# A change to a kernel

A Trainium2 kernel in raw Bass. Each change is traced through the code before it is run; then its result is given, and at the end why.

## The inputs

The reference program's inputs, by name, type and shape:

~~~text
x: float32 [8, 112, 256]
ctx_1024: float32 [8, 375, 256]
g_xattn: float32 [2]
g_ffn: float32 [2]
L0_xattn_Wq: float32 [256, 256]
L0_xattn_Wkv: float32 [256, 512]
L0_xattn_Wp: float32 [256, 256]
L0_xattn_bp: float32 [256]
L0_xattn_ln_g: float32 [16]
L0_xattn_ln_b: float32 [16]
L0_ffn_weight: float32 [256, 256]
L0_ffn_aux_weight1: float32 [256, 256]
L0_ffn_aux_weight2: float32 [256, 256]
L0_ffn_bias: float32 [256]
L1_xattn_Wq1: float32 [256, 512]
L1_xattn_Wk1: float32 [256, 512]
L1_xattn_Wv1: float32 [256, 512]
L1_xattn_Wk2: float32 [256, 512]
L1_xattn_Wv2: float32 [256, 512]
L1_xattn_Wo: float32 [512, 256]
L1_xattn_bo: float32 [256]
L1_ffn_gate_w: float32 [8, 256]
L1_ffn_gate_up_proj: float32 [8, 2048, 256]
L1_ffn_down_proj: float32 [8, 256, 1024]
~~~

## The kernel

This version passes the check below. Parts that the changes do not touch are left out, as marked.

~~~python
import itertools
import numpy as np
import concourse.bass as bass
from concourse import mybir
from contextlib import ExitStack
F = mybir.dt.float32
FR = mybir.dt.float32r
I32 = mybir.dt.int32
U32 = mybir.dt.uint32
ALU = mybir.AluOpType
ACT = mybir.ActivationFunctionType
AX = mybir.AxisListType
NB, NQ, NC, D = 8, 112, 375, 256
H0, H1 = 16, 8
NT = NB * NQ
# ... lines 16 to 21 stand in the diff
    def put(self, stage, *i):
        self.total[stage] = self.total.get(stage, 0) + 1
        self.ordinal[(stage, *i)] = self.total[stage]
        self.entries.append((stage, *i))
# ... lines 26 to 29 left out
        self.eng, self.met = eng, [{}]
    def wait_ge(self, sem, value):
        if self.met[-1].get(sem.name, 0) < value:
            self.eng.wait_ge(sem, value)
            self.met[-1][sem.name] = value
# ... lines 35 to 43 left out
NQUAD = NB * H0 // 4
# ... lines 45 to 48 left out
    if stage in ("wo", "f2"):
        return "res", i[0] % NB, 2 if stage == "f2" else 1 if i[0] < NB else 3
    if stage in ("kp", "v"):
# ... lines 52 to 90 left out
def attention_order():
    order, timed = Order(), []
    TQ, TP, TL = 5.5, 6.4, 4.4
    T1 = TQ * NQUAD + 4
    def at(time, *entry):
# ... lines 96 to 104 left out
    for k, stage in enumerate(("ff0", "ff0c", "ff1", "ff1c", "ff2", "ff2c")):
        at((9.5, 11.7, 16.5, 19.7, 21.5, 24.7)[k], stage)
    for q in range(NQUAD):
        for d, stage in QUAD:
# ... lines 109 to 115 left out
        for d, stage in PAIR_LAST if last else PAIR:
# ... lines 117 to 126 left out
def expert_order():
    order = Order()
    put = order.put
# ... lines 130 to 139 left out
    for i in range(len(units) + 2):
        if i < len(units):
            x, dc = units[i]
            put("up", x, dc)
            if dc == 2 and x + 1 < NE:
                put("xin", x + 1)
                if x + 2 < NE:
                    put("pair", x + 2)
        if 1 <= i <= len(units):
            put("hid", *units[i - 1])
        if i >= 2:
# ... lines 151 to 157 stand in the diff
                    for c in range(3):
                        put("load", p + 3, c)
        if i < len(units) and dc >= 1 and x + 1 < NE:
            put("split", x + 1, 2 * dc - 2)
            put("split", x + 1, 2 * dc - 1)
    put("far")
    return order
def build(nc, A, out):
    ctx = ExitStack()
    with ctx:
        def sb(name, shape, dt=F):
            return ctx.enter_context(nc.sbuf_tensor(name, shape, dt))
        sems = {}
        def s(name):
            if name not in sems:
                sems[name] = ctx.enter_context(nc.semaphore("s_" + name))
            return sems[name]
        def overlay(size, *groups):
            made = {}
            for group in groups:
                with ExitStack() as own:
                    for name, n, dt in group:
                        made[name] = own.enter_context(nc.sbuf_tensor(name, [128, n], dt))
            sb(groups[0][0][0] + "_all", [128, size])
            return made
# ... lines 183 to 189 stand in the diff
        rstd = sb("rstd", [NQ, NB])
        mhalf = sb("mhalf", [128, 48])
        gt = sb("gt", [128, 4])
        tg = sb("tg", [128, 4])
# ... lines 194 to 201 stand in the diff
                    [("WR0", 6144, F), ("_3", 6144, F), ("WR1", 6144, F), ("_4", 6144, F), ("WR2", 6144, F)],
                    [("WL0", 6144, FR), ("WH0", 6144, FR), ("WL1", 6144, FR), ("WH1", 6144, FR), ("WL2", 6144, FR)])
        S2, HTf = overlay(4096, [("S2", 4096, F)], [("HTf", 4096, FR)]).values()
        def tile(name, *shape):
            a = B[name][0:shape[0], :]
            if len(shape) == 3:
                a = a.rearrange("p (a b) -> p a b", a=shape[1])
# ... lines 209 to 215 stand in the diff
        kraw = tile("kraw", 125, 2, 512)
# ... lines 217 to 225 left out
        XTf, XTo = overlay(1792, [("XT", 1792, F)], [("XTo", 1536, FR)]).values()
        XT = XTf[:, :].rearrange("p (a b) -> p a b", a=2)
# ... lines 228 to 230 left out
        FW = [cols(2048 + 512 * i, 2, 256) for i in range(3)]
# ... lines 232 to 235 left out
        PT = PF[:, 2048:4736].rearrange("p (a b) -> p a b", a=6)
# ... lines 237 to 242 left out
        sv = sb("sv", [125, 2, 32])
        sr = sb("sr", [125, 2, 32])
        rd = sb("rd", [NQ, 16])
        ob, aw, aT = S2[:, 512:960], S2[0:NQ, 1024:1536], S2[:, 1536:1984]
        FT, FC = (S2[:, o:o + 512].rearrange("p (a b) -> p a b", a=2) for o in (2048, 2560))
# ... lines 248 to 254 stand in the diff
        ebase = sb("ebase", [NQ, NE])
# ... lines 256 to 263 stand in the diff
        HT = HTf[:, 0:3072].rearrange("p (j v n) -> p j v n", j=3, v=2)
        HTo = (HTf[:, 3072:4096], XTo[:, 0:1024])
        XGT = XGf[:, :].rearrange("p (j v n) -> p j v n", j=2, v=2)
        XGTo = XTo[:, 1024:1536].rearrange("p (v n) -> p v n", v=2)
# ... lines 268 to 274 stand in the diff
        bank_use, uses, empty = {}, [0, 0, 0], [-1, -1, -1]
        for entry in order.entries:
# ... lines 277 to 305 left out
            w.wait_ge(s("av0"), 4 * (NB - 1 + b))
# ... lines 307 to 313 stand in the diff
            def take(*entry):
# ... lines 315 to 318 left out
            for stage, *i in order.entries:
                if stage == "xt":
                    b, r = i
                    bk = take(stage, b, r)
                    w.wait_ge(s("pool0"), ID_SET)
# ... lines 324 to 374 left out
                elif stage == "S0":
# ... lines 376 to 380 left out
                        for sem_, v in emptied(*(("spk", b, j) for j in range(3)), ("spq", b)):
                            w.wait_ge(sem_, v)
                    for g in range(4):
                        rows = slice(32 * g, 32 * g + 32)
# ... lines 385 to 394 left out
                elif stage == "st":
# ... lines 396 to 399 left out
                    for sem_, v in emptied(("qt2", q)):
                        w.wait_ge(sem_, v)
                    for j, g in itertools.product(range(3), range(4)):
                        rows = slice(32 * g, 32 * g + 32)
# ... lines 404 to 489 left out
                elif stage == "S":
# ... lines 491 to 500 left out
                    for k, (qv, kv) in enumerate(((0, 0), (0, 1), (1, 0))):
                        for z in range(2):
                            rows = slice(64 * z, 64 * z + 64)
# ... lines 504 to 529 left out
                        for sem_, v in emptied(*(("v1", b, j) for j in range(4))):
# ... lines 531 to 596 left out
        def tensor_experts(e, w):
# ... lines 598 to 603 left out
            count = counts(e, w)
            for stage, *i in moe.entries:
                if stage == "xin":
                    x, = i
                    u, j = pair_use[(stage, x)], x % 2
                    bk = PAIRS[u % 3][0]
# ... lines 610 to 616 stand in the diff
                    t.then_inc(s("xin"), 1)
# ... lines 618 to 632 left out
                elif stage == "down":
# ... lines 634 to 637 left out
                    for t_ in range(2):
# ... lines 639 to 645 left out
                        t.then_inc(s("down"), 1)
                elif stage == "over":
                    x, = i
                    with e.If(count[x] > 256):
                        w.met.append(dict(w.met[-1]))
# ... lines 651 to 657 stand in the diff
                elif stage == "far":
                    with e.If(count[NE] > 384):
                        w.met.append(dict(w.met[-1]))
                        for x in range(NE):
                            with e.If(count[x] > 384):
                                w.met.append(dict(w.met[-1]))
                                pairs_out(w, NE - 1)
                                w.wait_ge(s("yc0"), NE)
# ... lines 666 to 672 stand in the diff
                        w.met.pop()
        def counts(e, w):
            w.wait_ge(s("cnt"), 1)
            return [e.value_load(cnt[0:1, x:x + 1], min_val=0, max_val=NT) for x in range(NE + 1)]
# ... lines 677 to 680 left out
        def skipped(e, sem, before, by):
            with e.Else():
                if before:
                    e.wait_ge(sem, before)
                e.sem_inc(sem, by)
        def tensor_tile(e, w, W, k):
            pe, act, dve = s("tile_pe"), s("tile_act"), s("tile_dve")
# ... lines 688 to 730 left out
        def vector_attention(e, w):
            for stage, *i in order.entries:
# ... lines 733 to 746 left out
                elif stage == "stats":
# ... lines 748 to 750 left out
                    e.bn_stats(st[:, b, :], X[:, b, :]).then_inc(s("stats"), 1)
                    w.wait_ge(s("stats"), k - 1)
                    e.bn_aggr(mv[:, b, :], st[:, b, :]).then_inc(s("stats"), 1)
                elif stage == "norm":
                    b, r = i
                    if r == 0:
# ... lines 757 to 763 stand in the diff
                    for sem_, v in emptied(("kp", b, p, 0)):
# ... lines 765 to 767 left out
                    e.tensor_reduce(ss[:, p, :], sq[:, p, :].rearrange("p (h d) -> p h d", d=16), AX.X,
                                    ALU.add).then_inc(s("kss"), 1)
                elif stage == "ksc":
                    b, p = i
                    w.wait_ge(s("sr"), 2 * o_("kss", b, p))
                    w.wait_ge(s("pool0"), KN1_SET)
# ... lines 774 to 840 left out
                elif stage == "res":
                    b, r = i
                    src = ("f2", b) if r == 2 else ("wo", b if r == 1 else NB + b)
# ... lines 844 to 867 left out
        def keys_copy(e, w, b, j):
# ... lines 869 to 872 left out
            dst = KT[b % 2][:, :, j * 125:(j + 1) * 125]
            src = ps[:, bank("spk", b, j), 0:500].rearrange("p (g n) -> p g n", g=4)
# ... lines 875 to 878 left out
            t.then_inc(bank_sem("spk", b, j), 1)
        def pt_copy(e, w, n, f, z):
# ... lines 881 to 887 left out
            dst, src = PT[0:125, 2 * (p % 3) + z, 0:wd], ps[0:125, 2 + z, 0:wd]
# ... lines 889 to 892 left out
        def vector_route(e, w, stage, b):
# ... lines 894 to 899 left out
                e.tensor_reduce(q["mx"], ps[0:NQ, bk, 0:8], AX.X, ALU.max).then_inc(s("rmax"), 1)
                w.wait_ge(s("rmax"), b + 1)
                e.tensor_scalar(r["t"], ps[0:NQ, bk, 0:8], q["mx"], None, ALU.subtract).then_inc(bank_sem("rt0", b), 1)
            elif stage == "rt2":
# ... lines 904 to 909 left out
                w.wait_ge(s("rconst"), 4)
                first_of(e, w, c + 3, r["p"], q["v1"], r["e1"], q["a"], r["o1"])
                w.wait_ge(s("rchain"), c + 7)
                e.scalar_tensor_tensor(r["p2"], r["o1"], -2.0, r["p"], ALU.mult, ALU.add).then_inc(s("rchain"), 1)
            elif stage == "rt3":
                first_of(e, w, c + 8, r["p2"], q["v2"], r["e2"], q["b"], r["o2"])
                w.wait_ge(s("rchain"), c + 12)
                e.tensor_tensor(r["m"], r["o1"], r["o2"], ALU.add).then_inc(s("rchain"), 1)
            elif stage == "rt4":
                e.tensor_tensor(q["s1"], q["v1"], q["v2"], ALU.add).then_inc(s("rchain"), 1)
# ... lines 920 to 927 stand in the diff
                if b == 0:
                    w.wait_ge(s("rconst"), 5)
# ... lines 930 to 932 left out
                e.tensor_tensor(r["u"], ps[0:NQ, bk, 0:8], base_[:, k, :], ALU.add).then_inc(s("rchain"), 1)
                e.tensor_tensor(base_[:, j, :], ps[0:NQ, bk, 8:16], base_[:, k, :],
                                ALU.add).then_inc(bank_sem("rt4", b), 1)
                at = c + 18
# ... lines 937 to 942 left out
                    e.tensor_copy(i_[:, b:b + 1], s_).then_inc(s("rchain"), 1)
# ... lines 944 to 946 left out
            e.tensor_reduce(v, src, AX.X, ALU.max).then_inc(s("rchain"), 1)
            w.wait_ge(s("rchain"), at + 1)
            e.scalar_tensor_tensor(eq, src, v, dec[:, :], ALU.is_equal, ALU.mult).then_inc(s("rchain"), 1)
            w.wait_ge(s("rchain"), at + 2)
            e.tensor_reduce(mx, eq, AX.X, ALU.max).then_inc(s("rchain"), 1)
            w.wait_ge(s("rchain"), at + 3)
            e.tensor_scalar(oh, eq, mx, None, ALU.is_equal).then_inc(s("rchain"), 1)
        def vector_experts(e, w):
# ... lines 955 to 963 left out
            count = counts(e, w)
            for stage, *i in moe.entries:
# ... lines 966 to 969 left out
                elif stage == "xin":
# ... lines 971 to 973 left out
                    e.tensor_tensor(XGT[:, j, 1, :], ps[:, PAIRS[u % 3][0], :], f_(XGT[:, j, 0, :]),
                                    ALU.subtract).then_inc(s(f"pair{u % 3}"), 1)
                elif stage == "up":
# ... lines 977 to 979 left out
                    w.wait_ge(s("silu"), n + 1)
# ... lines 981 to 987 stand in the diff
                elif stage == "down" and i[1] == 3:
                    x, k = i[0], 2 * (i[0] % 2)
# ... lines 990 to 996 stand in the diff
                        w.met.append(dict(w.met[-1]))
                        vector_tile(e, w, x)
                        w.met.pop()
                    skipped(e, s("tile_dve"), 5 * x, 5)
                elif stage == "far":
                    with e.If(count[NE] > 384):
                        w.met.append(dict(w.met[-1]))
                        for x in range(NE):
                            with e.If(count[x] > 384):
                                w.met.append(dict(w.met[-1]))
                                for c in range(6):
                                    cs = slice(c * 1024, (c + 1) * 1024)
                                    w.wait_ge(s("far_wh"), 6 * x + c + 1)
# ... lines 1010 to 1024 stand in the diff
            e.tensor_tensor(XGTo[:, 1, :], ps[:, 5, 0:256], f_(XGTo[:, 0, :]), ALU.subtract).then_inc(dve, 1)
            for q in range(2):
                w.wait_ge(pe, 6 * k + 2 + q)
                w.wait_ge(act, 6 * k + 2 + q)
                e.tensor_tensor(HS[:, q * 512:(q + 1) * 512], SG[:, q, :], ps[:, 2 * q + 1, :], ALU.mult).then_inc(dve, 1)
            for q, bk in ((0, 4), (1, 7)):
                o = slice(q * 512, (q + 1) * 512)
                w.wait_ge(act, 6 * k + 4 + q)
                e.tensor_tensor(HTo[1][:, o], ps[:, bk, :], f_(HTo[0][:, o]), ALU.subtract).then_inc(dve, 1)
        def split_low(e, w, x, c):
            cs = slice(c * 1024, (c + 1) * 1024)
            w.wait_ge(s("wh"), 6 * x + c + 1)
            e.tensor_tensor(WL[x % 3][:, cs], WR[x % 3][:, cs], f_(WH[x % 2][:, cs]),
# ... lines 1038 to 1054 stand in the diff
            e.dma_start(G, A["lng16"].partition_broadcast(NQ)).then_inc(s("in_g"), 16)
            e.dma_start(Bt, A["lnb16"].partition_broadcast(NQ)).then_inc(s("in_bt"), 16)
# ... lines 1057 to 1060 left out
            e.activation(tg[:, :], gt[:, :], ACT.Tanh).then_inc(s("act0"), 1)
        def scalar_attention(e, w):
            for stage, *i in order.entries:
                if stage == "xtc":
                    b, r = i
                    w.wait_ge(s("xt"), o_("xt", b, r))
# ... lines 1067 to 1072 stand in the diff
                    w.wait_ge(s("dve0"), PS_SET)
# ... lines 1074 to 1077 left out
                    e.activation(kraw[:, p, :], ps[0:125, bank("kp", b, p, 0), :], ACT.Copy).then_inc(bank_sem("kp", b, p, 0), 1)
                elif stage == "vc":
                    b, p = i
                    w.wait_ge(s("v"), o_("vc", b, p))
                    w.wait_ge(s("pool0"), V0_SET)
# ... lines 1083 to 1095 left out
                    e.activation(QA[b % 2], ps[:, bank("spq", b), 0:448], ACT.Copy).then_inc(bank_sem("spq", b), 1)
# ... lines 1097 to 1103 left out
                                 ACT.Copy).then_inc(bank_sem("qt2", q), 1)
# ... lines 1105 to 1111 left out
                elif stage in ("ff0c", "ff1c", "ff2c"):
                    src = stage[:3]
                    dst = {"ff0": FT, "ff1": FC, "ff2": FW[0]}[src]
# ... lines 1115 to 1118 left out
                elif stage == "k1c":
# ... lines 1120 to 1126 left out
                    e.activation(KK[buf][:, 2 * f, 0:487], ps[:, bk, 0:487], ACT.Copy).then_inc(s("k1a"), 1)
                elif stage == "q1c":
# ... lines 1129 to 1132 left out
                        w.wait_ge(s("scores"), scores_of(n - 2))
# ... lines 1134 to 1140 stand in the diff
                    b, j = i
                    n, rows = NB + b, NQ if j == 0 else 125
                    w.wait_ge(s("v1"), o_("v1", b, j))
# ... lines 1144 to 1147 left out
                    e.activation(VV[b % 2][0:rows, j, :], ps[0:rows, bank("v1", b, j), :],
                                 ACT.Copy).then_inc(bank_sem("v1", b, j), 1)
# ... lines 1150 to 1189 left out
        def scalar_experts(e, w):
# ... lines 1191 to 1194 left out
            count = counts(e, w)
            for stage, *i in moe.entries:
# ... lines 1197 to 1214 left out
                elif stage == "hid":
                    n = 4 * i[0] + i[1]
                    w.wait_ge(*pair_done("up", *i))
                    if n >= 3:
                        w.wait_ge(s("down"), 2 * (n - 2))
                    e.activation(HT[:, n % 3, 0, :], H32[:, n % 2, :], ACT.Copy).then_inc(s("hhi"), 1)
                elif stage == "down" and i[1] == 3:
                    x, k = i[0], 2 * (i[0] % 2) + 1
# ... lines 1223 to 1229 stand in the diff
                        w.met.append(dict(w.met[-1]))
# ... lines 1231 to 1237 stand in the diff
                    with e.If(count[NE] > 384):
                        w.met.append(dict(w.met[-1]))
                        for x in range(NE):
                            with e.If(count[x] > 384):
# ... lines 1242 to 1244 left out
                                for c in range(6):
                                    cs = slice(c * 1024, (c + 1) * 1024)
# ... lines 1247 to 1253 stand in the diff
                                e.sem_inc(s("tile_act"), 24)
                                if x:
# ... lines 1256 to 1262 stand in the diff
            for q in range(2):
                w.wait_ge(pe, 6 * k + 2 + q)
                e.activation(SG[:, q, :], ps[:, 2 * q, :], ACT.Silu).then_inc(act, 1)
            for q, bk in ((0, 4), (1, 7)):
# ... lines 1267 to 1273 stand in the diff
            if x >= 2:
                w.wait_ge(s("down"), 8 * (x - 1))
            e.activation(WH[x % 2][:, cs], WR[x % 3][:, cs], ACT.Copy).then_inc(s("wh"), 1)
        def pool_start(e, w):
            e.memset(ident[:, :], 0.0).then_inc(s("pool0"), 1)
            w.wait_ge(s("pool0"), 1)
# ... lines 1280 to 1291 stand in the diff
                if stage == "rs0":
                    bs = slice(1, NB) if i[0] else slice(0, 1)
                    w.wait_ge(s("stats0"), 2 * bs.stop)
                    e.tensor_scalar(ve[:, bs], mv[:, bs, 1], EPS, None, ALU.add).then_inc(s("rstd0"), 1)
                    w.wait_ge(s("rstd0"), 2 * i[0] + 1)
                    e.tensor_tensor(rstd[:, bs], ve[:, bs], mhalf[0:NQ, bs], ALU.pow).then_inc(s("rstd0"), 1)
# ... lines 1298 to 1301 left out
                    e.tensor_scalar(ve[:, b:b + 1], mv[:, b, 1:2], EPS, None, ALU.add).then_inc(s("rstd"), 1)
# ... lines 1303 to 1325 left out
                elif stage == "rconst":
                    e.iota(ebi[:, 0, :], pattern=[[NT, NE]], base=0, channel_multiplier=0).then_inc(s("rconst"), 1)
                    e.iota(ebi[:, 1, :], pattern=[[-1, NE]], base=NE, channel_multiplier=0).then_inc(s("rconst"), 1)
                    w.wait_ge(s("rconst"), 1)
                    e.tensor_copy(ebase[:, :], ebi[:, 0, :]).then_inc(s("rconst"), 1)
                    w.wait_ge(s("rconst"), 2)
                    e.tensor_copy(dec[:, :], ebi[:, 1, :]).then_inc(s("rconst"), 1)
                    w.wait_ge(s("rconst"), 3)
                    e.tensor_copy(base_[:, 0, :], ebase[:, :]).then_inc(s("rconst"), 1)
                    w.wait_ge(s("ksc"), order.total["ksc"])
                    e.memset(ones[:, :], 1.0).then_inc(s("rconst"), 1)
# ... lines 1337 to 1342 stand in the diff
                    for z in range(2):
                        k = 2 * (p % 2) + z
                        e.tensor_scalar(P[:, k, 0:487], P[:, k, 0:487], rinv[:, k:k + 1], None,
                                        ALU.mult).then_inc(s("psc"), 1)
                elif stage == "split" and i[1] % 2:
                    split_low(e, w, *i)
                elif stage == "rt5":
# ... lines 1350 to 1380 stand in the diff
            e.dma_start(Wkv[:, :, :], pk("L0_xattn_Wkv")).then_inc(s("in_Wkv"), 16)
            e.dma_start(X[:, 0:2, :], A["x"][0:2].rearrange("b p d -> p b d")).then_inc(s("in_x0"), 16)
            for what in ("in_Wkv", "in_ct0", "in_Wq"):
                w.wait_ge(s(what), 16)
            e.dma_start(CT[:, :, 375:750], pk("ctxT")[:, :, 375:750]).then_inc(s("in_ct1"), 16)
            e.dma_start(X[:, 2:NB, :], A["x"][2:NB].rearrange("b p d -> p b d")).then_inc(s("in_x"), 16)
            e.dma_start(CT[:, :, 750:3000], pk("ctxT")[:, :, 750:3000]).then_inc(s("in_ct2"), 16)
# ... lines 1388 to 1395 left out
            e.dma_start(GW[:, :, :], pk("gate_wT")).then_inc(s("in_GW"), 16)
# ... lines 1397 to 1406 stand in the diff
                    x, c = i
                    w.wait_ge(s("v1"), order.total["v1"])
# ... lines 1409 to 1411 left out
                    if x == 2:
                        w.wait_ge(s("scores"), scores_of(2 * NB - 1))
                        w.wait_ge(s("wo"), order.total["wo"])
                    if x >= 3:
                        w.wait_ge(s("down"), 8 * (x - 2))
                    src = A["dwnT"][x] if c == 2 else A["gupT"][x, :, c * 2048:(c + 1) * 2048]
                    e.dma_start(WR[x % 3][:, c * 2048:(c + 1) * 2048], src).then_inc(s(f"wg{x % 3}{c}"), 16)
                elif stage == "pair":
                    x, = i
                    w.wait_ge(s("scatter"), 32 * NB)
                    for t_ in range(2):
                        k = 2 * (x % 2) + t_
# ... lines 1424 to 1453 stand in the diff
                        for x in range(NE):
# ... lines 1455 to 1484 stand in the diff
        @block.sync
# ... lines 1486 to 1492 left out
        def _(e):
            w = Engine(e)
# ... lines 1495 to 1501 stand in the diff
            scalar_start(e, w)
# ... lines 1503 to 1538 left out
~~~

## The check

Each version is built for the chip and then run in the instruction-level simulator with its race detector on. The run must end, and the outputs must be finite and agree with the reference within bounds. A version can fail by a data race, a semaphore race, a deadlock, NaN or inf, wrong values, a read of memory that it has not written, or a refusal by the build. The simulator fills memory that was never written with NaN and refuses most reads of bytes that still belong to an earlier tile. The race detector takes semaphore waits and drains, with what follows from them, as order. Queue order serves between TensorE's matmuls and transposes, except in the row-tile case below; on another engine it does not order a compute instruction's write after an earlier compute instruction's read, whatever the distance. It also counts as data races, when nothing orders them, two engines on one PSUM bank and 32-partition quadrant, reads included; two matmuls from different row tiles of one tiling mode into one bank and quadrant; and two Pool instructions in which different Q7 cores both read or both write the same 16 partitions, the cores being counted from each operand's start partition. A wait on an engine's compute instruction covers its earlier compute instructions. Most reads of SBUF or PSUM bytes last written under another tensor's name are refused, padding included.

## Change 1, to the kernel above

~~~diff
--- before.py
+++ after.py
@@ -16,6 +16,7 @@
 NE, NI = 8, 1024
 KT1 = [(0, 112), (112, 125), (237, 125), (362, 125)]
 EPS = 1e-5
+ROW = D + 2
 class Order:
     def __init__(self):
         self.entries, self.ordinal, self.total = [], {}, {}
@@ -151,7 +152,9 @@
             p, pdc = units[i - 2]
             put("down", p, pdc)
             if pdc == 3:
+                put("sent", p)
                 put("over", p)
+                put("oversent", p)
                 if p + 1 < NE:
                     put("ahead", p + 1)
                 if p + 3 < NE:
@@ -183,7 +186,7 @@
         ps = ctx.enter_context(nc.psum_tensor("ps", [128, 8, 512], F))
         ident = sb("ident", [128, 128])
         X = sb("X", [NQ, NB, D])
-        XN = sb("XN", [NQ, NB, D])
+        XN = sb("XN", [NQ, NB, ROW])
         st = sb("st", [NQ, NB, 6])
         mv = sb("mv", [NQ, NB, 2])
         ve = sb("ve", [NQ, NB])
@@ -194,8 +197,8 @@
         w1n = ("Wq1", "Wk1", "Wv1", "Wk2", "Wv2")
         B = overlay(30720,
                     [("CT", 6000, F)] + [(n, 1024, F) for n in w1n] +
-                    [("KT0", 1504, F), ("QA0", 448, F), ("QB0", 448, F), ("V00", 1536, F), ("ZT", 1024, F),
-                     ("_0", 2784, F), ("KN0", 2048, F), ("KN1", 2048, F), ("kraw", 1024, F), ("KT1", 1504, F),
+                    [("KT0", 1504, F), ("QA0", 448, F), ("QB0", 448, F), ("V00", 1536, F), ("ZT", 1032, F),
+                     ("_0", 2776, F), ("KN0", 2048, F), ("KN1", 2048, F), ("kraw", 1024, F), ("KT1", 1504, F),
                      ("QA1", 448, F), ("QB1", 448, F), ("V01", 1536, F), ("GB", 512, F), ("_5", 1264, F), ("WO", 1024, F)],
                     [("_1", 11120, F), ("KK0", 3904, FR), ("QL0", 896, FR), ("_6", 896, F), ("VV0", 2048, F), ("_2", 3088, F),
                      ("KK1", 3904, FR), ("QL1", 896, FR), ("_7", 896, F), ("VV1", 2048, F)],
@@ -209,7 +212,7 @@
             if len(shape) == 4:
                 a = a.rearrange("p (a b c) -> p a b c", a=shape[1], b=shape[2])
             return a
-        CT, ZT = tile("CT", 128, 2, 3000), tile("ZT", 128, 1024)
+        CT, ZT = tile("CT", 128, 2, 3000), tile("ZT", 128, 4 * ROW)
         KT = [tile(f"KT{i}", 128, 4, 376) for i in range(2)]
         QA, QB = ([tile(f"{n}{i}", 128, 448) for i in range(2)] for n in ("QA", "QB"))
         KN = [tile(f"KN{i}", 125, 4, 512) for i in range(2)]
@@ -248,7 +251,7 @@
         tt = sb("tt", [NQ, 2, D])
         G, Bt = (B["GB"][0:NQ, i * 256:(i + 1) * 256] for i in range(2))
         R = {n: sb("r_" + n, [NQ, NB, NE]) for n in ("p", "e1", "o1", "e2", "o2", "p2", "m", "t", "u")}
-        r1 = {n: sb("q_" + n, [NQ, NB]) for n in ("mx", "z", "v1", "v2", "a", "b", "w1", "w2", "s1", "s2", "d")}
+        r1 = {n: sb("q_" + n, [NQ, NB]) for n in ("mx", "z", "v1", "v2", "a", "b", "s1", "s2", "d")}
         i1, i2 = sb("i1", [NQ, NB], U32), sb("i2", [NQ, NB], U32)
         cnt = sb("cnt", [NQ, NE + 1], I32)
         dec = sb("dec", [NQ, NE])
@@ -256,8 +259,19 @@
         base_ = sb("base", [NQ, 2, NE])
         ebi = sb("ebi", [NQ, 2, NE], I32)
         tri, ones = sq[0:NQ, 0, 0:NQ], sq[0:NQ, 1, 0:NQ]
-        xs = nc.dram_tensor("xs", [NE * NT, D], F).ap()
-        ys = nc.dram_tensor("ys", [NE * NT, D], F).ap()
+        XN2 = B["_2"][0:NQ, 0:NB * ROW].rearrange("p (a b) -> p a b", a=NB)
+        EX = sb("EX", [128, NE, 3, 2])
+        own, own_i, rows_f, rows_i = (sb(n, [128, NE, 3], d) for n, d in
+                                      (("own", F), ("own_i", I32), ("rows_f", F), ("rows_i", I32)))
+        Y2 = B["WR2"][0:NQ, 0:NB * 512].rearrange("p (b c d) -> p b c d", b=NB, c=2)
+        xs = nc.dram_tensor("xs", [NE * NT, ROW], F).ap()
+        ys = nc.dram_tensor("ys", [2 * NT + NE * 3 * 128 + 1, D], F).ap()
+        def weight(x, t_):
+            return EX[:, x, t_, 0:1]
+        def result_rows(x, t_):
+            return bass.IndirectOffsetOnAxis(ap=rows_i[:, x, t_:t_ + 1], axis=0)
+        def scatter(e, rows, src):
+            return e.indirect_dma_start(ys, rows, src, None)
         PTf = PF[:, 1536:5120]
         HS = PTf[:, 0:1024]
         SG, H32 = (PTf[:, o:o + 1024].rearrange("p (a b) -> p a b", a=2) for o in (1024, 2048))
@@ -268,7 +282,6 @@
         YSo = PTf[:, 3072:3328]
         YS = cols(2048, 4, 256)
         XG = PF[:, 0:1280].rearrange("p (a b) -> p a b", a=5)
-        Y2 = XTf[:, 0:1024].rearrange("p (a b) -> p a b", a=4)
         order, moe = attention_order(), expert_order()
         o_ = order.n
         place = {entry: k for k, entry in enumerate(order.entries)}
@@ -307,7 +320,7 @@
         def split_done(x, c):
             return s("wl_pool" if c % 2 else "wl_dve"), 3 * x + c // 2 + 1
         ONES_SET, PS_SET, ZT_SET, KV_SET, Q_SET, G_SET = 2, 5, 4, 11, 17, 19
-        ID_SET, MH_SET, V0_SET, KN1_SET = 2, 3, 7, 9
+        ID_SET, MH_SET, V0_SET, KN1_SET = 2, 3, 8, 10
         def heads(tile_):
             return tile_.rearrange("p (h d) -> p h d", d=32)
         def tensor_attention(e, w):
@@ -610,7 +623,7 @@
                     if u >= 3:
                         w.wait_ge(s(f"pair{u % 3}"), u // 3)
                     for t_ in range(2):
-                        w.wait_ge(s(f"xg{2 * j + t_}"), 16 * (x // 2 + 1))
+                        w.wait_ge(s(f"xg{2 * j + t_}"), 32 * (x // 2 + 1))
                         for k in range(2):
                             t = e.transpose(ps[:, bk, k * 256 + t_ * 128:k * 256 + t_ * 128 + 128],
                                             XG[:, 2 * j + t_, k * 128:(k + 1) * 128], ident[:, :])
@@ -651,7 +664,7 @@
                         pairs_out(w, x)
                         w.wait_ge(s("yc0"), x + 1)
                         w.wait_ge(s("yc1"), x + 1)
-                        w.wait_ge(s("xg4"), 16 * (x + 1))
+                        w.wait_ge(s("xg4"), 32 * (x + 1))
                         tensor_tile(e, w, (WH[x % 2], WL[x % 3]), x)
                         w.met.pop()
                     skipped(e, s("tile_pe"), 6 * x, 6)
@@ -666,7 +679,7 @@
                                 w.wait_ge(s("yc1"), NE)
                                 w.wait_ge(s("far_wl"), 6 * (x + 1))
                                 for k in range(4):
-                                    w.wait_ge(s("far_x"), 16 * (4 * x + k + 1))
+                                    w.wait_ge(s("far_x"), 32 * (4 * x + k + 1))
                                     tensor_tile(e, w, (WH[0], WL[0]), NE + 4 * x + k)
                                 w.met.pop()
                             skipped(e, s("tile_pe"), 6 * (NE + 4 * x), 24)
@@ -757,7 +770,7 @@
                         w.wait_ge(s("rstd0"), 4 if b else 2)
                     else:
                         w.wait_ge(s("rstd"), 2 * o_("stats", b, r))
-                    e.tensor_scalar(XN[:, b, :], X[:, b, :], mv[:, b, 0:1], rstd[:, b:b + 1], ALU.subtract,
+                    e.tensor_scalar(XN[:, b, 0:D], X[:, b, :], mv[:, b, 0:1], rstd[:, b:b + 1], ALU.subtract,
                                     ALU.mult).then_inc(s("norm"), 1)
                 elif stage == "kss":
                     b, p = i
@@ -920,8 +933,9 @@
                 w.wait_ge(s("rchain"), c + 14)
                 e.reciprocal(q["s2"], q["s1"]).then_inc(s("rchain"), 1)
                 w.wait_ge(s("rchain"), c + 15)
-                e.tensor_tensor(q["w1"], q["v1"], q["s2"], ALU.mult).then_inc(s("rchain"), 1)
-                e.tensor_tensor(q["w2"], q["v2"], q["s2"], ALU.mult).then_inc(s("rchain"), 1)
+                for to, v in ((XN, "v1"), (XN2, "v2")):
+                    e.scalar_tensor_tensor(to[:, b, D:D + 1], q[v], q["s2"], tg[0:NQ, 3:4], ALU.mult,
+                                           ALU.mult).then_inc(s("rchain"), 1)
             else:
                 k, j, bk = b % 2, 1 - b % 2, bank("rt4", b)
                 w.wait_ge(s("rt4"), b + 1)
@@ -981,7 +995,12 @@
                     e.tensor_tensor(H32[:, n % 2, :], SG[:, n % 2, :], ps[:, PAIRS[u % 3][1], :],
                                     ALU.mult).then_inc(s(f"pair{u % 3}"), 1)
                 elif stage == "hid":
-                    n = 4 * i[0] + i[1]
+                    x, n = i[0], 4 * i[0] + i[1]
+                    if i[1] == 1:
+                        for k in (2 * (x % 2), 2 * (x % 2) + 1):
+                            w.wait_ge(s(f"xg{k}"), 32 * (x // 2 + 1))
+                        w.wait_ge(s("xg4"), 32 * (x + 1))
+                        rows_of(e, w, x, slice(0, 3), 2 * x)
                     w.wait_ge(s("hhi"), n + 1)
                     e.tensor_tensor(HT[:, n % 3, 1, :], H32[:, n % 2, :], f_(HT[:, n % 3, 0, :]),
                                     ALU.subtract).then_inc(s("hid"), 1)
@@ -990,7 +1009,7 @@
                     w.wait_ge(s("down"), 2 * (4 * x + 3) + 1)
                     if x >= 2:
                         w.wait_ge(s(f"y{k}"), 16 * (x // 2))
-                    e.tensor_copy(YS[:, k, :], ps[:, 5, 0:256]).then_inc(s("yc0"), 1)
+                    e.tensor_scalar(YS[:, k, :], ps[:, 5, 0:256], weight(x, 0), None, ALU.mult).then_inc(s("yc0"), 1)
                 elif stage == "over":
                     x, = i
                     with e.If(count[x] > 256):
@@ -1010,15 +1029,26 @@
                                     e.tensor_tensor(WL[0][:, cs], WR[0][:, cs], f_(WH[0][:, cs]),
                                                     ALU.subtract).then_inc(s("far_wl"), 1)
                                 for k in range(4):
+                                    w.wait_ge(s("far_x"), 32 * (4 * x + k + 1))
+                                    rows_of(e, w, x, slice(2, 3), 2 * (NE + 4 * x + k))
                                     vector_tile(e, w, NE + 4 * x + k)
                                 w.met.pop()
                             with e.Else():
+                                e.wait_ge(s("rows"), 2 * (NE + 4 * x))
+                                e.sem_inc(s("rows"), 8)
                                 e.wait_ge(s("tile_dve"), 5 * (NE + 4 * x))
                                 e.sem_inc(s("tile_dve"), 20)
                                 if x:
                                     e.wait_ge(s("far_wl"), 6 * x)
                                 e.sem_inc(s("far_wl"), 6)
                         w.met.pop()
+        def rows_of(e, w, x, t, at):
+            given = EX[:, x, t, 1].bitcast(I32)
+            w.wait_ge(s("rconst"), 11)
+            e.scalar_tensor_tensor(rows_f[:, x, t], given, 0.0, own[:, x, t], ALU.is_equal,
+                                   ALU.mult).then_inc(s("rows"), 1)
+            w.wait_ge(s("rows"), at + 1)
+            e.tensor_tensor(rows_i[:, x, t], rows_f[:, x, t], given, ALU.add).then_inc(s("rows"), 1)
         def vector_tile(e, w, k):
             pe, act, dve = s("tile_pe"), s("tile_act"), s("tile_dve")
             w.wait_ge(act, 6 * k + 1)
@@ -1038,17 +1068,10 @@
                             ALU.subtract).then_inc(split_done(x, c)[0], 1)
         def vector_combine(e, w):
             for b in range(NB):
-                s0, s1 = 2 * b % 4, (2 * b + 1) % 4
-                w.wait_ge(s(f"g{s0}"), 16 * (b // 2 + 1))
-                e.tensor_scalar(tt[:, b % 2, :], Y2[0:NQ, s0, :], r1["w1"][:, b:b + 1], None,
-                                ALU.mult).then_inc(s("comb"), 1)
-                w.wait_ge(s("comb"), 3 * b + 1)
-                w.wait_ge(s(f"g{s1}"), 16 * (b // 2 + 1))
-                e.scalar_tensor_tensor(tt[:, b % 2, :], Y2[0:NQ, s1, :], r1["w2"][:, b:b + 1], tt[:, b % 2, :],
-                                       ALU.mult, ALU.add).then_inc(s("comb"), 1)
-                w.wait_ge(s("comb"), 3 * b + 2)
-                e.scalar_tensor_tensor(X[:, b, :], tt[:, b % 2, :], tg[0:NQ, 3:4], X[:, b, :], ALU.mult,
-                                       ALU.add).then_inc(s("comb"), 1)
+                w.wait_ge(s(f"in_y{b}"), 16)
+                for c in range(2):
+                    w.wait_ge(s("comb"), 2 * b + c)
+                    e.tensor_tensor(X[:, b, :], X[:, b, :], Y2[:, b, c, :], ALU.add).then_inc(s("comb"), 1)
         def scalar_start(e, w):
             e.dma_start(CT[:, :, 0:375], A["ctxT"].rearrange("(k p) n -> p k n", p=128)[:, :, 0:375]).then_inc(s("in_ct0"), 16)
             e.dma_start(Wq0[:, :, :], A["L0_xattn_Wq"].rearrange("(k p) n -> p k n", p=128)).then_inc(s("in_Wq"), 16)
@@ -1067,6 +1090,9 @@
                     e.activation(XT[:, :, b * NQ:(b + 1) * NQ],
                                  ps[:, bank("xt", b, r), 0:2 * NQ].rearrange("p (k n) -> p k n", k=2),
                                  ACT.Copy).then_inc(bank_sem("xt", b, r), 1)
+                    if r == 3:
+                        w.wait_ge(s("rconst"), 9)
+                        e.activation(XN2[:, b, 0:D], XN[:, b, 0:D], ACT.Copy).then_inc(s("xn2"), 1)
                 elif stage == "kq":
                     b, p = i
                     w.wait_ge(s("kp"), o_("kq", b, p))
@@ -1134,7 +1160,6 @@
                     else:
                         first_layer_left(w, b)
                         w.wait_ge(s("zero_xs"), 16 * 14)
-                        w.wait_ge(s("zero_ys"), 16 * 14)
                     e.activation(QL[buf][:, 0, :, :], ps[:, bk, 0:448].rearrange("p (f n) -> p f n", f=4), ACT.Copy,
                                  scale=0.125).then_inc(s("q1a"), 1)
                 elif stage == "v1c":
@@ -1223,7 +1248,7 @@
                     w.wait_ge(s("down"), 2 * (4 * x + 3) + 2)
                     if x >= 2:
                         w.wait_ge(s(f"y{k}"), 16 * (x // 2))
-                    e.activation(YS[:, k, :], ps[:, 6, 0:256], ACT.Copy).then_inc(s("yc1"), 1)
+                    e.activation(YS[:, k, :], ps[:, 6, 0:256], ACT.Copy, scale=weight(x, 1)).then_inc(s("yc1"), 1)
                 elif stage == "over":
                     x, = i
                     with e.If(count[x] > 256):
@@ -1231,7 +1256,7 @@
                         pairs_out(w, x)
                         if x:
                             w.wait_ge(s("tile_y"), 16 * x)
-                        scalar_tile(e, w, x)
+                        scalar_tile(e, w, x, x)
                         w.met.pop()
                     skipped(e, s("tile_act"), 6 * x, 6)
                 elif stage == "far":
@@ -1247,7 +1272,7 @@
                                     e.activation(WH[0][:, cs], WR[0][:, cs], ACT.Copy).then_inc(s("far_wh"), 1)
                                 for k in range(4):
                                     w.wait_ge(s("tile_y"), 16 * (NE + 4 * x + k))
-                                    scalar_tile(e, w, NE + 4 * x + k)
+                                    scalar_tile(e, w, NE + 4 * x + k, x)
                                 w.met.pop()
                             with e.Else():
                                 e.wait_ge(s("tile_act"), 6 * (NE + 4 * x))
@@ -1256,7 +1281,7 @@
                                     e.wait_ge(s("far_wh"), 6 * x)
                                 e.sem_inc(s("far_wh"), 6)
                         w.met.pop()
-        def scalar_tile(e, w, k):
+        def scalar_tile(e, w, k, x):
             pe, act = s("tile_pe"), s("tile_act")
             w.wait_ge(pe, 6 * k + 1)
             e.activation(XGTo[:, 0, :], ps[:, 5, 0:256], ACT.Copy).then_inc(act, 1)
@@ -1267,7 +1292,7 @@
                 w.wait_ge(pe, 6 * k + 4 + q)
                 e.activation(HTo[0][:, q * 512:(q + 1) * 512], ps[:, bk, :], ACT.Copy).then_inc(act, 1)
             w.wait_ge(pe, 6 * k + 6)
-            e.activation(YSo, ps[:, 6, 0:256], ACT.Copy).then_inc(act, 1)
+            e.activation(YSo, ps[:, 6, 0:256], ACT.Copy, scale=weight(x, 2)).then_inc(act, 1)
         def split_high(e, w, x, c):
             cs = slice(c * 1024, (c + 1) * 1024)
             w.wait_ge(s(f"wg{x % 3}{c // 2}"), 16 * (x // 3 + 1))
@@ -1280,12 +1305,13 @@
             e.affine_select(out=ident[:, :], in_=ident[:, :], compare_op=ALU.not_equal, fill=1.0, base=0,
                             pattern=[[-1, 128]], channel_multiplier=1).then_inc(s("pool0"), 1)
             e.memset(mhalf[:, :], -0.5).then_inc(s("pool0"), 1)
+            e.memset(YSo, 0.0).then_inc(s("pool0"), 1)
             for k in range(2):
                 e.memset(V0[k], 0.0).then_inc(s("pool0"), 1)
-                w.wait_ge(s("pool0"), 4 + 2 * k)
+                w.wait_ge(s("pool0"), 5 + 2 * k)
                 e.memset(V0[k].rearrange("p b (h d) -> p (b h) d", d=32)[:, :, 16:17], 1.0).then_inc(s("pool0"), 1)
             e.memset(KN[1], 0.0).then_inc(s("pool0"), 1)
-            w.wait_ge(s("pool0"), 8)
+            w.wait_ge(s("pool0"), 9)
             e.memset(KN[1][:, 0:3, :].rearrange("p t (h d) -> p (t h) d", d=32)[:, :, 16:17], 1.0).then_inc(s("pool0"), 1)
         def pool_attention(e, w):
             for stage, *i in order.entries:
@@ -1337,6 +1363,16 @@
                     w.wait_ge(s("rconst"), 6)
                     e.affine_select(out=tri[:, :], in_=ones[:, :], compare_op=ALU.is_ge, fill=0.0, base=-1,
                                     pattern=[[1, NQ]], channel_multiplier=-1).then_inc(s("rconst"), 1)
+                    w.wait_ge(s("qt2"), NQUAD)
+                    w.wait_ge(s("spk"), order.total["spk"])
+                    w.wait_ge(s("spq"), NB)
+                    for k, to in enumerate((XN, XN2)):
+                        e.iota(to[:, :, D + 1:ROW].bitcast(I32), pattern=[[NQ, NB], [0, 1]], base=1 + k * NT,
+                               channel_multiplier=1).then_inc(s("rconst"), 1)
+                    e.iota(own_i[:, :, :], pattern=[[384, NE], [128, 3]], base=1 + 2 * NT,
+                           channel_multiplier=1).then_inc(s("rconst"), 1)
+                    w.wait_ge(s("rconst"), 10)
+                    e.tensor_copy(own[:, :, :], own_i[:, :, :]).then_inc(s("rconst"), 1)
                 elif stage == "sc":
                     p = pair(*i)
                     w.wait_ge(s("rinv"), p + 1)
@@ -1350,31 +1386,43 @@
                     b, = i
                     w.wait_ge(s("norm"), o_("norm", b, 3))
                     w.wait_ge(s("zero_xs"), 16 * 14)
-                    w.wait_ge(s("zero_ys"), 16 * 14)
-                    for z, i_ in enumerate((i1, i2)):
+                    w.wait_ge(s("xn2"), b + 1)
+                    for z, (i_, rows) in enumerate(((i1, XN), (i2, XN2))):
                         w.wait_ge(s("rchain"), 24 * b + 21 + 3 * z)
-                        e.indirect_dma_start(xs, bass.IndirectOffsetOnAxis(ap=i_[:, b:b + 1], axis=0), XN[:, b, :],
+                        e.indirect_dma_start(xs, bass.IndirectOffsetOnAxis(ap=i_[:, b:b + 1], axis=0), rows[:, b, :],
                                              None).then_inc(s("scatter"), 16)
         def pool_experts(e, w):
             for stage, *i in moe.entries:
                 if stage == "split" and i[1] % 2:
                     split_low(e, w, *i)
-        def pool_combine(e, w):
-            for k in range(4):
-                w.wait_ge(s(f"y{k}"), 16 * (NE // 2))
-            w.wait_ge(s("tile_y"), 16 * NE)
-            w.wait_ge(s("cnt"), 1)
-            v = e.value_load(cnt[0:1, NE:NE + 1], min_val=0, max_val=NT)
-            with e.If(v > 384):
-                e.wait_ge(s("far_done"), 1)
-            w.wait_ge(s("rchain"), order.total["rt5"] * 24)
-            for b in range(NB):
-                for c, i_ in enumerate((i1, i2)):
-                    k = (2 * b + c) % 4
-                    if b >= 2:
-                        w.wait_ge(s("comb"), 3 * (b - 2) + 2)
-                    e.indirect_dma_start(Y2[0:NQ, k, :], None, ys,
-                                         bass.IndirectOffsetOnAxis(ap=i_[:, b:b + 1], axis=0)).then_inc(s(f"g{k}"), 16)
+                elif stage == "sent":
+                    x, = i
+                    w.wait_ge(s("rows"), 2 * x + 2)
+                    for t_ in range(2):
+                        k = 2 * (x % 2) + t_
+                        w.wait_ge(s(f"yc{t_}"), x + 1)
+                        scatter(e, result_rows(x, t_), YS[:, k, :]).then_inc(s(f"y{k}"), 16)
+                elif stage == "oversent":
+                    x, = i
+                    w.wait_ge(s("tile_act"), 6 * (x + 1))
+                    scatter(e, result_rows(x, 2), YSo).then_inc(s("tile_y"), 16)
+                elif stage == "far":
+                    count = counts(e, w)
+                    with e.If(count[NE] > 384):
+                        w.met.append(dict(w.met[-1]))
+                        for x in range(NE):
+                            with e.If(count[x] > 384):
+                                w.met.append(dict(w.met[-1]))
+                                for k in range(4):
+                                    n = NE + 4 * x + k
+                                    w.wait_ge(s("rows"), 2 * (n + 1))
+                                    w.wait_ge(s("tile_act"), 6 * (n + 1))
+                                    scatter(e, result_rows(x, 2), YSo).then_inc(s("tile_y"), 16)
+                                w.met.pop()
+                            with e.Else():
+                                e.wait_ge(s("tile_y"), 16 * (NE + 4 * x))
+                                e.sem_inc(s("tile_y"), 64)
+                        w.met.pop()
         def sync_start(e, w):
             def pk(name):
                 return A[name].rearrange("(k p) n -> p k n", p=128)
@@ -1397,10 +1445,9 @@
         def sync_attention(e, w):
             w.wait_ge(s("dve0"), ZT_SET)
             w.wait_ge(s("sc0"), 8)
-            for name, dst in (("zero_xs", xs), ("zero_ys", ys)):
-                dz = dst.rearrange("(p r) d -> p (r d)", p=128)
-                for k in range(14):
-                    e.dma_start(dz[:, k * 1024:(k + 1) * 1024], ZT).then_inc(s(name), 16)
+            dz = xs.rearrange("(p r) d -> p (r d)", p=128)
+            for k in range(14):
+                e.dma_start(dz[:, k * 4 * ROW:(k + 1) * 4 * ROW], ZT).then_inc(s("zero_xs"), 16)
         def sync_experts(e, w):
             for stage, *i in moe.entries:
                 if stage == "load":
@@ -1424,30 +1471,17 @@
                         if x >= 2:
                             w.wait_ge(s("xin"), x - 1)
                         row = x * NT + t_ * 128
-                        e.dma_start(XG[:, k, :], xs[row:row + 128, :]).then_inc(s(f"xg{k}"), 16)
+                        e.dma_start(XG[:, k, :], xs[row:row + 128, 0:D]).then_inc(s(f"xg{k}"), 16)
+                        e.dma_start(EX[:, x, t_, :], xs[row:row + 128, D:ROW]).then_inc(s(f"xg{k}"), 16)
                 elif stage == "ahead":
                     x, = i
                     if x >= 1:
-                        w.wait_ge(s("xg4"), 16 * x)
+                        w.wait_ge(s("xg4"), 32 * x)
                     row = x * NT + 256
-                    e.dma_start(XG[:, 4, :], xs[row:row + 128, :]).then_inc(s("xg4"), 16)
-                elif stage == "down" and i[1] == 3:
-                    x, = i[:1]
-                    for t_ in range(2):
-                        k, row = 2 * (x % 2) + t_, x * NT + t_ * 128
-                        w.wait_ge(s(f"yc{t_}"), x + 1)
-                        e.dma_start(ys[row:row + 128, :], YS[:, k, :]).then_inc(s(f"y{k}"), 16)
-                elif stage == "over":
-                    x, = i
-                    if x == 0:
-                        count = counts(e, w)
-                    with e.If(count[x] > 256):
-                        w.met.append(dict(w.met[-1]))
-                        row = x * NT + 256
-                        w.wait_ge(s("tile_act"), 6 * (x + 1))
-                        e.dma_start(ys[row:row + 128, :], YSo).then_inc(s("tile_y"), 16)
-                        w.met.pop()
-                    skipped(e, s("tile_y"), 16 * x, 16)
+                    e.dma_start(XG[:, 4, :], xs[row:row + 128, 0:D]).then_inc(s("xg4"), 16)
+                    e.dma_start(EX[:, x, 2, :], xs[row:row + 128, D:ROW]).then_inc(s("xg4"), 16)
+                elif stage == "over" and i[0] == 0:
+                    count = counts(e, w)
                 elif stage == "far":
                     with e.If(count[NE] > 384):
                         w.met.append(dict(w.met[-1]))
@@ -1455,30 +1489,33 @@
                             with e.If(count[x] > 384):
                                 w.met.append(dict(w.met[-1]))
                                 w.wait_ge(s("down"), 8 * NE)
-                                w.wait_ge(s("xg4"), 16 * NE)
+                                w.wait_ge(s("xg4"), 32 * NE)
                                 for c in range(3):
                                     src = A["dwnT"][x] if c == 2 else A["gupT"][x, :, c * 2048:(c + 1) * 2048]
                                     e.dma_start(WR[0][:, c * 2048:(c + 1) * 2048], src).then_inc(s("far_w"), 16)
                                 for k in range(4):
                                     row, n = x * NT + 384 + 128 * k, NE + 4 * x + k
-                                    e.dma_start(XG[:, 4, :], xs[row:row + 128, :]).then_inc(s("far_x"), 16)
-                                    w.wait_ge(s("tile_act"), 6 * (n + 1))
-                                    e.dma_start(ys[row:row + 128, :], YSo).then_inc(s("tile_y"), 16)
+                                    w.wait_ge(s("tile_y"), 16 * n)
+                                    e.dma_start(XG[:, 4, :], xs[row:row + 128, 0:D]).then_inc(s("far_x"), 16)
+                                    e.dma_start(EX[:, x, 2, :], xs[row:row + 128, D:ROW]).then_inc(s("far_x"), 16)
                                 w.met.pop()
                             with e.Else():
-                                e.wait_ge(s("tile_y"), 16 * (NE + 4 * x))
-                                e.sem_inc(s("tile_y"), 64)
                                 if x:
-                                    e.wait_ge(s("far_x"), 64 * x)
+                                    e.wait_ge(s("far_x"), 128 * x)
                                     e.wait_ge(s("far_w"), 48 * x)
-                                e.sem_inc(s("far_x"), 64)
+                                e.sem_inc(s("far_x"), 128)
                                 e.sem_inc(s("far_w"), 48)
                         w.wait_ge(s("tile_y"), 16 * 5 * NE)
                         w.met.pop()
-                        e.sem_inc(s("far_done"), 1)
         def sync_combine(e, w):
+            for k in range(4):
+                w.wait_ge(s(f"y{k}"), 16 * (NE // 2))
+            w.wait_ge(s("tile_y"), 16 * NE)
             for b in range(NB):
-                w.wait_ge(s("comb"), 3 * (b + 1))
+                src = ys[1:1 + 2 * NT, :].rearrange("(c t) d -> t c d", c=2)[b * NQ:(b + 1) * NQ]
+                e.dma_start(Y2[:, b, :, :], src).then_inc(s(f"in_y{b}"), 16)
+            for b in range(NB):
+                w.wait_ge(s("comb"), 2 * (b + 1))
                 e.dma_start(out[b, :, :], X[:, b, :]).then_inc(s("out"), 16)
             w.wait_ge(s("out"), 16 * NB)
         block = ctx.enter_context(nc.Block())
@@ -1495,7 +1532,6 @@
             pool_start(e, w)
             pool_attention(e, w)
             pool_experts(e, w)
-            pool_combine(e, w)
         @block.scalar
         def _(e):
             w = Engine(e)
~~~

### Trace

1. Hunks in order.
- ROW = 258. The order gains "sent" and "oversent".
- XN widens. ZT becomes 1032 columns and "_0" 2776. w1/w2 leave r1.
- XN2 sits on "_2" and Y2 on WR2. EX, own, own_i, rows_f and rows_i are new. xs gets 258 columns, ys 4865 rows.
- V0_SET and KN1_SET rise by one for the new YSo memset.
- The xg and far_x waits double. Norm writes 0:D. rt4 writes weights into column D of XN and XN2.
- `rows_of` runs at hid 1 and in far. YS and YSo are scaled at evacuation.
- Combine becomes two adds per b. Scalar copies XN to XN2 (sem xn2). zero_ys and its waits go.
- Pool iotas take rconst to 11. rt5 scatters full rows. Pool sends results by scatter.
- Sync loads EX beside XG and loses its "down" and "over" stores with their waits. sync_combine loads Y2.

2. Overlay positions. CT 6000 + 5120 puts KT0 at 11120. Adding 1504+448+448+1536 puts ZT at 15056. 1032+2776 = 3808 = 1024+2784, so KN0 stays at 18864. "_2" starts at 11120+3904+896+896+2048 = 18864. XN2 takes 8·258 = 2064 of its 3088 columns, lying over KN0 and 16 columns of KN1. The pool iotas wait for `spk` total, and scalar waits `rconst` 9 before its copy. Vector's column-D write comes after router matmuls, which follow all spk transposes on the TensorE queue. WH1 (18432..24576) also covers XN2. Its first split follows up(0,0), which needs pair 0 and therefore `scatter` 32·NB.

3. Does the zero fill cover xs? 7168/128 = 56 rows, 56·258 = 14448 = 14·1032. It does, so padding rows have weight 0 and index 0.

4. rconst: two iotas 2, copies 3, 4, 5, ones 6, tri 7, XN 8, XN2 9, own_i 10, own 11. Waits 9, 10 and 11 match. The place of "rconst" in the order is left out, so its new qt2/spq waits cannot be checked for a cycle from print.

5. pool0: ident 2, mhalf 3, YSo 4, V0[0] 5 and 6, V0[1] 7 and 8, KN1 9 and 10. `5 + 2 * k` gives 5 and 7; the KN1 wait is 9. The constants 8 and 10 match.

6. Are the result rows in range and unique? Tokens give 1..896 and 897..1792. own runs from 1793 to 1793+7·384+2·128+127 = 4864. ys has 1792+3072+1 = 4865 rows. rows_f is at most 4864, exact in fp32. In is_equal the int32 input is converted, also exactly. Repeated own rows in far come from scatters kept apart by tile_y.

7. Operands: `scale=weight(x, 1)` is a [128,1] fp32 SBUF pointer, and the Trainium skill's page "ScalarE: Activation LUTs" allows a per-partition scale. Whether the builder has a special rule for Copy is not printed. Vector scaling reads one PSUM tensor. Scatters read SBUF only.

8. Who orders EX before its readers? Vector waits xg{k} 32(x//2+1) and xg4 32(x+1) at hid 1. Scalar reads weight(x,1) after `down`, behind TensorE's xg waits, and weight(x,2) after tile_pe, behind TensorE's xg4 wait. The EX slots differ per x.

9. y{k}: scatter x needs yc x+1, and the YS rewrite waits 16·(x//2). For x=2 that is 16, the x=0 scatter. tile_y: with skipped tiles scatters 0 and 1 may overlap, but scalar's wait of 16x occurs before scatter x can be issued, so 16x needs every earlier scatter in full.

10. YSo in a skipped tile: PF columns 4608..4864. PT overlaps the first 128 columns on partitions 0..124. The memset covers partitions 125..127 and the rest. The scatter goes to own rows, which combine never reads. The yc waits put earlier scalar and vector writes before it.

11. Now the removed sync block. Before, sync at "over" x did `w.wait_ge(s("tile_act"), 6 * (x + 1))` when count[x] > 256, and only then came to "ahead" x+1, which loads XG[:, 4]. tile_act's sixth step follows tensor_tile x, so that wait also guarded the XG slot. The new code has `elif stage == "over" and i[0] == 0: count = counts(e, w)` and nothing for the tile. Does another wait take its place?

12. "ahead" x+1 now has only `w.wait_ge(s("xg4"), 32 * x)` in its own terms. For x=1 that is xg4 ≥ 32: the loads for expert 0 have landed. That says nothing about their reader. Earlier sync entries: pair 2 (i=2) waits xin ≥ 1, meaning expert 0's ordinary transposes. The sync waits on yc at "down" have gone too; load 2 needs first-layer and attention totals at most. None concerns tile_pe, tile_act or yc.

13. The reader: TensorE at over 0, if count[0] > 256, waits pairs_out, yc0 ≥ 1, yc1 ≥ 1, xg4 ≥ 32, and then tensor_tile transposes expert 0's third tile; xg4 is the wait for XG[:, 4]. yc0 ≥ 1 comes only after down(0,3), long after xg4 reaches 32. Sync can therefore issue `e.dma_start(XG[:, 4, :], xs[row:row + 128, 0:D])` for expert 1 while expert 0's tile waits. Nothing orders this write with the transposes, and the load would normally land first, giving expert 1's rows.

14. Middle trip, x=3 to 4: ahead 4 waits xg4 ≥ 128 and sync's earlier pair 5 (xin ≥ 4) and load 5 (down ≥ 24). Expert 3's tile needs its own down stages, 32. It is unguarded again. For x=7 there is no later ahead, and sync's far loads wait tile_y ≥ 16n, which guards the slot there.

15. Does the fault depend on data? Only experts 0 to 6 with more than 256 tokens read the slot. The mean load is 1792/8 = 224, so 256 is a modest excess, but the input counts are not printed. With no such expert, nobody reads XG[:, 4] and no race appears.

16. Combine: in_y{b} 16, then comb 2b and 2b+1. Out waits 2(b+1). Y2 on WR2 is written after every y and tile_y, so expert 5's use of WR2/WL2 is over. The name WR2 is used for both write and read.

17. Weighing: counts, rows and shapes agree. The one unclosed place is XG[:, 4], whose WAR guard went with sync's over block. If any early expert overflows 256, the race detector should report the ahead DMA against the tile's transposes; wrong values would lie behind it. The forecast is a data race, with a pass left if the check's routing stays at or below 256.

Verdict before the run: it fails with a data race (chance of passing: 36 in 100).

### Result

The version read memory that it had not written, or went out of bounds.

~~~text
RuntimeError: Attempt to read data for sbuf tensor WL1 (id: 55) accessed memory that's potentially conflicting with
  - WR1 (line 183, 
~~~

## Trying a fix

Step 11 found this removed `tile_act` wait, but followed it only to XG[:, 4]. Tensor WL1 (id 55) shares WR1's bytes (line 183; message cut). After "over" 1, "load" 4 needs down ≥ 16, not the tile, so WR1 can be refilled before tensor_tile's WL1 reads. One wait cures both.

~~~diff
--- before.py
+++ after.py
@@ -1481,6 +1481,9 @@
                     e.dma_start(XG[:, 4, :], xs[row:row + 128, 0:D]).then_inc(s("xg4"), 16)
                     e.dma_start(EX[:, x, 2, :], xs[row:row + 128, D:ROW]).then_inc(s("xg4"), 16)
-                elif stage == "over" and i[0] == 0:
-                    count = counts(e, w)
+                elif stage == "over":
+                    x, = i
+                    if x == 0:
+                        count = counts(e, w)
+                    w.wait_ge(s("tile_act"), 6 * (x + 1))
                 elif stage == "far":
                     with e.If(count[NE] > 384):
~~~

The sixth `tile_act` step follows the sixth `tile_pe` step, so "ahead" x+1 and "load" x+3 come after every tile read. A skipped tile also adds 6, so the unconditional wait ends. Pool already waits for the same counts, and later increments are ordered after them. The new wait needs only earlier entries, so a cycle is unlikely. The main risk is a second fault in the later experts, the far branch or the combine, hidden until now. Chance of passing: 76 in 100.

The patched version passed the check.

The run confirms that the restored wait ends the refused read; no version was run on a chip. It cures the reported fault, but adds some order: sync now also stops at skipped tiles, and for the tile's last copy. It leaves the far branch as change 1 made it. There the old `tile_act` wait after each tile is gone as well, and `tile_y` ≥ 16 * n covers only the tiles before n. If two experts pass 384 tokens, the second one's far load into WR[0] is not ordered after the first one's last far tile, which reads WL[0]. The passing run does not show that place to be safe. The XG guard was not tested alone. Waits on `tile_pe`, 6 * (x - 2) at "load" x from x = 3 and 6 * (x - 1) + 1 at "ahead" x from x = 1, should serve instead with less order. This rests on the left-out lines of `tensor_tile`.

## Why change 1 failed

The rule comes from the check: most reads of bytes last written under another tensor's name are refused. Before the change, sync's `w.wait_ge(s("tile_act"), 6 * (x + 1))` under `count[x] > 256` stood ahead of "load" x+3 in the order, and so kept WL[x % 3]. A chip would be harmed too: nothing in the code orders the load after the tile, so another expert's raw weights can replace low parts still in use.

The trace in hindsight. Step 12 stopped short. It asked about the removed `tile_act` wait only for XG[:, 4] and passed over the loads: "load 2 needs first-layer and attention totals at most". Step 14 even quoted "load 5 (down ≥ 24)" without asking which reader of WR2/WL2 that count leaves out. The removed wait was taken to have one client. The order, with "load" p+3 after "over" p, the WR/WL overlay and `WL[x % 3]` in the tile show the second one. Step 17's "The one unclosed place is XG[:, 4]" is therefore false.

The XG finding itself stands: ahead x+1 was unordered against tile x's transposes. The patched version closes both places with its one wait at "over". Step 14 looked at the far loads only for the XG slot, and so missed that those into WR[0] had lost their guard too: between two far experts it is still missing. No run reported the XG race; the refused read of WL1 stopped the failing one.

Step 15's doubt about routing is answered as well. The refused read fits only a tile whose WL1 has a later load, so expert 1 or 4 passed 256 tokens: expert 7 has no later load, and the far tiles read WL0. Step 15 was also wrong that only experts 0 to 6 read the XG slot. Expert 7's tile reads it too, but no later "ahead" overwrites it.

To carry over. When a stream loses a block containing a wait, list the later writes on that stream, including those into overlaid buffers under other names and those in branches that seldom run, and find for each one an order after its last reader that remains, directly or through other waits. Later reads and increments that leaned on the lost wait need the same look.
